# A change to a kernel

A Trainium2 kernel in Tile. Each change is traced through the code before it is run; then its result is given, and at the end why.

## The inputs

From the reference program:

~~~python
kernel_name = 'mk_adaln_attn_ffn_d1_seqx_r4_3b4c06'
~~~

The reference program's inputs, by name, type and shape:

~~~text
x: float32 [32, 64, 1024]
itok_B_0_2: int32 [32]
itok_B_0_7: int32 [32]
L0_cond_W: float32 [1024, 1024]
L0_cond_lora_A: float32 [5, 1024, 32]
L0_cond_lora_B_w: float32 [1024, 32]
L0_attn_w_qkv: float32 [1536, 1024]
L0_attn_b_qkv: float32 [1536]
L0_attn_w_o: float32 [1024, 1024]
L0_attn_b_o: float32 [1024]
L0_cond2_W: float32 [1024, 1024]
L0_cond2_Wr: float32 [8, 1024]
L0_cond2_A: float32 [8, 16, 1024]
L0_cond2_B: float32 [8, 1024, 16]
L0_ffn_W_base: float32 [1024, 1024]
L0_ffn_b_base: float32 [1024]
L0_ffn_W_router: float32 [8, 1024]
L0_ffn_A: float32 [8, 16, 1024]
L0_ffn_B: float32 [8, 1024, 16]
~~~

## The kernel

This version passes the check below. Parts that the changes do not touch are left out, as marked.

~~~python
import math
from contextlib import ExitStack
from functools import partial
import numpy as np
import concourse.bacc as bacc
import concourse.bass as bass
import concourse.tile as tile
from concourse import mybir
from concourse._compat import with_exitstack
from concourse.bass_utils import run_bass_kernel_spmd
F32 = mybir.dt.float32
I32 = mybir.dt.int32
# ... lines 13 to 15 left out
P = 128
D = 1024
KC = D // P
B, S = 32, 64
T = B * S
HD, NH, NKV = 32, 32, 8
E, R = 8, 16
NL, LR = 5, 32
TH = T // 2
BH = TH // S
NT = TH // P
NS = TH // 512
BS = 512 // S
WG = 256
NQ = D + 2 * NKV * HD
NF = D + E * R + E
# ... lines 32 to 64 left out
def block_kernel(ctx: ExitStack, tc: tile.TileContext, a, out: bass.AP):
    nc = tc.nc
    PSUM = bass.MemoryType.PSUM
    const = ctx.enter_context(tc.tile_pool(name="const", bufs=1))
    xp = ctx.enter_context(tc.tile_pool(name="xp", bufs=1))
    wp = ctx.enter_context(tc.tile_pool(name="wp", bufs=2))
    scratch = ctx.enter_context(tc.tile_pool(name="scratch", bufs=1, space=bass.MemoryType.DRAM))
# ... lines 72 to 78 left out
    def tmp(name):
        return tp.tile([P, 512], F32, tag="t", name=name)
    def small(name):
        return sm.tile([P, NT, E], F32, tag="small", name=name, bufs=12)
    late = {}
# ... lines 84 to 97 left out
    in_order.enter_context(
        tc.manual_schedule(
            engines={mybir.EngineType.SP, mybir.EngineType.PE, mybir.EngineType.DVE}
# ... lines 101 to 110 left out
    rows_of = const.tile([P, B], I32, tag="rows_of", name="rows_of")
# ... lines 112 to 129 left out
    H = KC // 2
# ... lines 131 to 167 left out
    def columns(name, pool, b, n, h=H):
        tiles = [pool.tile([P, h, 512], F32, tag=f"sum{j}", name=f"sum{j}_{name}") for j in range(4)]
# ... lines 170 to 178 left out
    class Group:
# ... lines 180 to 190 left out
        def right(self, x, kc):
# ... lines 192 to 196 left out
        def sum(self, x):
            return tmp(f"{self.name}_{x}")[:, : self.n]
        def mult(self, ps, left, right, first=False):
# ... lines 200 to 208 left out
        def more(self, ps, r, c):
# ... lines 210 to 215 left out
        def p1(self):
# ... lines 217 to 220 left out
        def p6(self):
# ... lines 222 to 230 left out
        def p7(self):
# ... lines 232 to 235 left out
        def out11(self):
            self.out(1, 1, self.z, self.add11)
        def p2(self):
# ... lines 239 to 244 left out
        def p3(self):
# ... lines 246 to 248 left out
        def p4(self):
# ... lines 250 to 260 left out
        def early(self):
            for step in self.EARLY:
                getattr(self, step)()
    class Quarter(Group):
        def sum(self, x):
            if x != "u1":
                self.pair = tmp(f"{self.name}_{x}")
            at = self.n if x == "u1" else 0
            return self.pair[:, at : at + self.n]
        def begin(self):
            self.p1()
            self.p6()
        def middle(self):
            for step in (self.p5, self.p2, self.p7, self.out11):
                step()
        def end(self):
            self.p4()
            self.p3()
    SEVEN = (
        *(("p1", "11", "11"), ("p6", "s2", "t2"), ("p2", "12", "21"), ("p7", "s3", "t3")),
        *(("p5", "s1", "t1"), ("p3", "s4", "22"), ("p4", "22", "t4")),
    )
    PRIOR = {"p6": "a", "p2": "a", "p7": "b", "p3": "b", "p4": "c"}
    KEPT = {"p1": "a", "p6": "b", "p7": "c", "p5": "z"}
    OUT = {"p2": (0, 0), "p3": (0, 1), "p4": (1, 0), "p5": (1, 1)}
    class RankGroup(Group):
        def __init__(self, name, w, s, t, out, rank, z_bank=group_bank):
            super().__init__(name, w, s, t, out, late=True)
            self.rank, self.z_bank = rank, z_bank
        def rows(self, ps, r, c, at):
            lhs, rhs = self.rank(r, c, slice(at * LR, (at + 1) * LR))
            nc.tensor.matmul(ps, lhs, rhs, start=False, stop=True, skip_group_check=True)
        def p5(self):
            self.z = self.z_bank(f"{self.name}_z")[:, : self.n]
            self.mult(self.z, "s1", "t1", True)
        def last_rows(self):
            self.rows(self.z, 0, 1, 3)
        def out01(self):
            self.out(0, 1, self.z, self.add01)
        def together(self, held=None):
            for at, (ps, r, c) in enumerate(((self.x, 0, 0), (self.y, 1, 0), (self.z, 1, 1))):
                self.rows(ps, r, c, at)
            if held is not None:
                held.last_rows()
            self.out11()
            self.out(0, 0, self.x, None)
            if held is not None:
                held.out01()
        def p4(self):
            self.mult(self.y, "22", "t4")
            self.out(1, 0, self.y, self.add10)
        def p3(self):
            self.mult(self.z, "s4", "22")
        def main(self, begun=0, held=None):
            steps = (
                *(self.p1, self.p6, self.p5, self.p7, self.p2),
                *(lambda: self.together(held), self.p4, self.p3),
            )
            for step in steps[begun:]:
                step()
    def load_w(from_, name):
        w = wp.tile([P, KC, WG], F32, tag="w", name=f"w_{name}")
# ... lines 323 to 340 stand in the diff
        n = BS // len(tiles)
        ps = ps_tile(f"h_{hf}_{s}")
        rows = tmp(f"rows_{hf}_{s}")
        def half(i):
            for b in range(BS):
                for g in range(4):
                    kc = i * 4 + g
                    nc.tensor.matmul(
                        ps[g * LR : (g + 1) * LR, b * S : (b + 1) * S],
                        tiles[b // n][:, b % n, kc * LR : (kc + 1) * LR],
                        x[kc][:, (s * BS + b) * S : (s * BS + b + 1) * S],
# ... lines 352 to 355 left out
            if i == 1:
                nc.scalar.mul(rows, ps, 0.5)
        def stacked():
            ps = ps_tile(f"low_{hf}_{s}")
            nc.tensor.matmul(ps, stack, rows, start=True, stop=True)
            nc.scalar.copy(low[:, s * 512 : (s + 1) * 512], ps)
        return lambda: half(0), lambda: half(1), stacked
    def new_low(hf):
        return hp.tile([P, TH], F32, tag="hw", name=f"low_{hf}")
    later = []
    def done_later():
        while later:
            later.pop(0)()
    cqkv = scratch.tile([P, KC, NQ], F32, tag="cqkv", name="cqkv")
    cffn = scratch.tile([P, KC, NF], F32, tag="cffn", name="cffn")
    cf7 = scratch.tile([P, 7, 8, 2, 2, P], F32, tag="cf7", name="cf7")
    FACTORS = ("s1", "s2", "11", "21", "12", "22", "s3", "s4")
    b1q = const.tile([P, NQ], F32, tag="b1q", name="b1q")
    b1d = const.tile([P, 5, P], F32, tag="b1d", name="b1d")
    b2s = scratch.tile([P, NF], F32, tag="b2s", name="b2s")
    wos = scratch.tile([P, 8, 4, 2, P], F32, tag="wos", name="wos")
    def differences(dst, src, n):
        v = src[:, : n * 2 * P].rearrange("p (g r o) -> p g r o", r=2, o=P)
        nc.gpsimd.tensor_sub(dst, v[:, :, 0, :], v[:, :, 1, :])
    with tc.tile_pool(name="gen", bufs=1) as gen:
        def low_rows(name, low, right, n, dst):
            for at in range(0, n, 512):
                m = min(512, n - at)
                ps = ps_tile(f"{name}_{at}")
                for kc in range(KC):
                    nc.tensor.matmul(
                        ps[:, :m], low[:, kc, :], right[:, kc, at : at + m],
                        start=kc == 0, stop=kc == KC - 1,
                    )
                rows = tmp(f"{name}o_{at}")
                nc.scalar.copy(rows[:, :m], ps[:, :m])
                nc.scalar.dma_start(dst[:, at : at + m], rows[:, :m])
        def rank_rows(name, low, right, n, dst):
            banks = {at: ps_tile(f"{name}_{at}") for at in range(0, n, 512)}
            def stacked(at, rows):
                ps = ps_tile(f"{name}s_{at}")
                nc.tensor.matmul(ps, stack, rows, start=True, stop=True)
                nc.scalar.copy(dst[:, at : at + 512], ps)
            def half(i):
                for at, ps in banks.items():
                    for g in range(4):
                        kc = i * H + g
                        nc.tensor.matmul(
                            ps[g * LR : (g + 1) * LR], low[:, kc, :], right[:, kc, at : at + 512],
                            start=i == 0, stop=i == 1,
                        )
                    if i == 1:
                        rows = tmp(f"{name}o_{at}")
                        nc.scalar.copy(rows, ps)
                        later.append(lambda at=at, rows=rows: stacked(at, rows))
            return lambda: half(0), lambda: half(1)
        def halves(right, n):
            return lambda kc, c: right[:, kc, c * n // 2 : (c + 1) * n // 2]
        def sums_of(name, right, n):
            t = Columns(halves(right, n), n // 2, H, [None] * 4)
            def make(*which):
                for j in which:
                    s = gen.tile([P, H, 512], F32, tag=f"sum{j}", name=f"sum{j}_{name}")
                    t.tiles[j] = [s[:, kc, :] for kc in range(H)]
                    for kc in range(H):
                        t.make(kc, (j,))
            return t, make
        def multiply(
            name, inner, t, n, dst, at, diagonal=False, first=(), order=None, after={}, kept=None
        ):
            h = n // 2
            ws, groups = list(first), {}
            which = (0, 1, 2, 3) if kept is None else (0, 2, 1, 3)
            def load(g):
                while len(ws) <= min(g, 3):
                    ws.append(load_w(a[inner][which[len(ws)]], f"{name}{len(ws)}"))
            def out(g, r, c, ps, add):
                o = tmp(f"{name}{g}{r}{c}")[:, :h] if kept is None else kept(g, r, c)
                if add is None:
                    nc.scalar.copy(o, ps)
                else:
                    nc.vector.tensor_add(o, ps, add)
# ... lines 438 to 440 left out
                if kept is None:
                    nc.scalar.dma_start(dst[:, g + r * H, at + c * h : at + (c + 1) * h], o)
            done = list(order) if order is not None else [(0, step) for step in Group.EARLY]
            done += [(g, step) for g in range(done[-1][0] + 1, 4) for step in Group.MAIN]
            for g, step in done:
                if g not in groups:
                    load(g + 1)
                    s = weight_sums(ws[g], f"{name}{g}")
                    groups[g] = Group(f"{name}{g}", ws[g], s, t, partial(out, g))
                getattr(groups[g], step)()
                if (g, step) in after:
                    after[g, step](ws[g])
        wq = gen.tile([P, KC, D], F32, tag="right", name="wq")
        wkv = gen.tile([P, KC, NQ - D], F32, tag="wkv", name="wkv")
        w3 = gen.tile([P, KC, D], F32, tag="right", name="w3")
        w3x = gen.tile([P, KC, NF - D], F32, tag="w3x", name="w3x")
        b1 = gen.tile([P, KC, LR], F32, tag="b1", name="b1")
        w0, w1 = (wp.tile([P, KC, WG], F32, tag="w", name=f"w_cq{g}") for g in range(2))
        first_half, second_half = slice(0, H), slice(H, KC)
        outs = [slice(r * P, (r + 1) * P) for r in range(2)]
        nc.sync.dma_start(w0[:, first_half, outs[0]], a["w1"][0, :, first_half, outs[0]])
        for c in range(2):
            cols = slice(c * D // 2, (c + 1) * D // 2)
            for kc in range(H):
# ... lines 465 to 468 left out
        nc.sync.dma_start(w0[:, first_half, outs[1]], a["w1"][0, :, first_half, outs[1]])
        nc.sync.dma_start(w0[:, second_half], a["w1"][0, :, second_half])
        for kc in range(H, KC):
# ... lines 472 to 476 left out
        t_cq = columns("cq", gen, halves(wq, D), 512)
        for j in range(3):
            for kc in range(H):
                t_cq.make(kc, (j,))
        t_ckv, make_ckv = sums_of("ckv", wkv, NQ - D)
        t_cf, make_cf = sums_of("cf", w3, D)
        first_pass = {}
# ... lines 484 to 490 stand in the diff
            first_pass["x"], first_pass["low"] = load_x(0), new_low(0)
        def first_ranks(s):
            *halves_of_ranks, stacked = ranks(0, s, first_pass["x"], first_pass[s], first_pass["low"])
            for step in halves_of_ranks:
                step()
            later.append(stacked)
            if s == 0:
                gather_first(1)
        def after_first_sum(w):
            done_later()
            for kc in range(H):
# ... lines 502 to 507 left out
        multiply(
            "cq", "w1", t_cq, D, cqkv, 0, first=(w0, w1),
            order=[
                *((0, "p1"), (1, "p1"), (0, "p2"), (1, "p2"), (0, "p6"), (0, "p5"), (0, "p7"), (1, "p6")),
                *((0, "out11"), (0, "p4"), (1, "p5"), (1, "p7"), (0, "p3"), (1, "out11"), (1, "p4"), (1, "p3")),
            ],
            after={
                (0, "p1"): lambda w: b1q_rows[0](),
                (0, "p2"): load_first,
                (0, "p6"): after_first_sum,
                (1, "p3"): load_kv,
                (2, "p7"): lambda w: first_ranks(0),
                (2, "p4"): lambda w: done_later(),
                (3, "p7"): lambda w: first_ranks(1),
                (3, "out11"): lambda w: make_ckv(0, 1, 2),
                (3, "p4"): lambda w: done_later(),
# ... lines 524 to 528 left out
        def load_w3(w):
            nc.sync.dma_start(w3, a["w3"][:, :, :D])
            nc.sync.dma_start(w3x, a["w3"][:, :, D:])
        multiply(
            "ckv", "w1", t_ckv, NQ - D, cqkv, D,
            after={
                (0, "p1"): lambda w: b1kv_rows[1](),
                (0, "p7"): lambda w: done_later(),
                (1, "p4"): load_w3,
                (3, "out11"): lambda w: make_cf(0, 1),
# ... lines 539 to 542 left out
        b2 = hp.tile([P, TH], F32, tag="hw", name="b2").rearrange("p (k o) -> p k o", o=P)
        nc.sync.dma_start(b2, a["b2"])
        def narrow(g, w):
            for r in range(2):
                ps = ps_tile(f"cx{g}{r}")
                for kc in range(KC):
                    nc.tensor.matmul(
                        ps[:, : NF - D], w[:, kc, r * P : (r + 1) * P], w3x[:, kc, :],
                        start=kc == 0, stop=kc == KC - 1,
                    )
                o = tmp(f"cx{g}{r}")[:, : NF - D]
                nc.scalar.copy(o, ps[:, : NF - D])
                nc.scalar.dma_start(cffn[:, (0, 2, 1, 3)[g] + r * H, D:], o)
        def wo_sums(*ns):
            for n in ns:
                wo = gen.tile([P, H, WG], F32, tag="w_os", name=f"w_os{n}")
                nc.sync.dma_start(wo, a["wo"][n % 4, :, n // 4 * H : (n // 4 + 1) * H, :])
                s = gen.tile([P, 4, 2, P], F32, tag="s_os", name=f"s_os{n}")
                weight_sums(wo, None, s)
                nc.gpsimd.dma_start(wos[:, n], s)
        cf = gen.tile([P, 2, 2, 2, 512], F32, tag="wkv", name="cf")
        at_of = {left: n for n, (_, left, _) in enumerate(SEVEN)}
        def block_of(left):
            r, k = int(left[0]) - 1, int(left[1]) - 1
            return [cf[:, i, k, r, :] for i in range(2)]
        sums_of_cf = {}
        def level_one(kappa, j, x, y, op):
            if kappa == 1 and j == 1:
                wide = gen.tile([P, H, 512], F32, tag="sum0", name="cfs1")
                spare.extend(wide[:, i, :] for i in range(4))
            s = [spare.pop() if spare else tmp(f"cfs{kappa}{j}{i}") for i in range(2)]
            for i in range(2):
                op(s[i], x[i], y[i])
            sums_of_cf[j] = s
        spare = []
        def level_two(kappa, left, x):
            def pairs(v):
                return v.rearrange("p (s o) -> p s o", s=2)
            a11, a21, a12, a22 = (pairs(v)[:, i] for v in x for i in range(2))
            s, t = (tmp(f"cft{kappa}{left}{i}") for i in range(2))
            s1, s2, s3, s4 = (pairs(v)[:, i] for v in (s, t) for i in range(2))
            nc.vector.tensor_add(s1, a21, a22)
            nc.vector.tensor_sub(s2, s1, a11)
            nc.vector.tensor_sub(s3, a11, a21)
            nc.vector.tensor_sub(s4, a12, s2)
            for at, two in enumerate((s, *x, t)):
                nc.sync.dma_start(
                    cf7[:, at_of[left], 2 * at : 2 * at + 2, kappa].rearrange("p s q o -> p s (q o)"),
                    pairs(two),
                )
        def levels(kappa):
            s = sums_of_cf
            v = nc.vector
            one, two = partial(level_one, kappa), partial(level_two, kappa)
            b11, b12, b21, b22 = (block_of(x) for x in ("11", "12", "21", "22"))
            return [
                lambda: one(1, b21, b22, v.tensor_add),
                lambda: two("22", b22),
                lambda: two("s1", s[1]),
                lambda: one(2, s[1], b11, v.tensor_sub),
                lambda: two("s2", s[2]),
                lambda: one(3, b11, b21, v.tensor_sub),
                lambda: two("11", b11),
                lambda: one(4, b12, s[2], v.tensor_sub),
                lambda: two("12", b12),
                lambda: two("s3", s[3]),
                lambda: two("s4", s[4]),
            ]
        steps = levels(0)
        def next_steps(n, *more):
            def do(w):
                for _ in range(n):
                    steps.pop(0)()
                for step in more:
                    step(w)
            return do
        def first_w(w):
            narrow(2, w)
            first_pass["w"] = load_w(cqkv[:, :, 4 * WG : 5 * WG], "qk04")
        multiply(
            "cf", "w2", t_cf, D, None, 0, diagonal=True, kept=lambda g, r, c: cf[:, g % 2, r, c, :],
            after={
                (0, "p1"): lambda w: (low_rows("b2x", b2, w3x, NF - D, b2s[:, D:]), wo_sums(0)),
                (0, "p7"): lambda w: wo_sums(1),
                (0, "p3"): lambda w: (narrow(0, w), wo_sums(2)),
                (1, "p6"): lambda w: wo_sums(3),
                (1, "p7"): lambda w: wo_sums(4),
                (1, "p4"): lambda w: (narrow(1, w), wo_sums(5)),
                (2, "p1"): next_steps(2),
                (2, "p6"): next_steps(2, lambda w: wo_sums(6)),
                (2, "p7"): next_steps(1),
                (2, "out11"): next_steps(2),
                (2, "p2"): next_steps(2),
                (2, "p3"): next_steps(1, lambda w: wo_sums(7)),
                (2, "p4"): next_steps(1, first_w),
                (3, "p4"): lambda w: narrow(3, w),
            },
        )
        for half in range(2):
            at = slice(half * 512, (half + 1) * 512)
            low_rows(f"b2f{half}", b2, w3[:, :, at], 512, b2s[:, at])
        for step in levels(1):
            step()
    late["logits"] = const.tile([P, KC, 32], F32, tag="wr", name="wr")
    nc.sync.dma_start(late["logits"], a["wr2"])
    in_order.close()
    def load_late():
        nc.sync.dma_start(late["logits"][:, :, E : 2 * E], cffn[:, :, NF - E :])
    def gates_of(n, hf, lgv, more):
        nm = f"r{n}_{hf}"
        def wide(v):
            return v.unsqueeze(2).to_broadcast([P, NT, E])
        def one(name):
            return sm.tile([P, NT], F32, tag="one", name=f"{name}{nm}", bufs=10)
        em = em8.unsqueeze(1).to_broadcast([P, NT, E])
        l1 = small(f"l1{nm}")
        nc.vector.tensor_add(l1, lgv, more)
        def first_max(lv, k):
            m = one(f"m{k}")
            nc.vector.tensor_reduce(m, lv, AX.X, ALU.max)
            eq = small(f"eq{k}{nm}")
            nc.vector.tensor_tensor(eq, lv, wide(m), ALU.is_equal)
            nc.vector.tensor_mul(eq, eq, em)
            i = one(f"i{k}")
            nc.vector.tensor_reduce(i, eq, AX.X, ALU.min)
            oh = small(f"oh{k}{nm}")
            nc.vector.tensor_tensor(oh, em, wide(i), ALU.is_equal)
# ... lines 670 to 672 left out
        nc.vector.scalar_tensor_tensor(l2, oh1, -3e38, l1, ALU.mult, ALU.add)
        m2, oh2 = first_max(l2, 2)
        e = one("e")
        nc.vector.tensor_sub(e, m2, m1)
        nc.scalar.activation(e, e, AF.Exp)
        g1 = one("g1")
        nc.vector.tensor_scalar(g1, e, 0.5, 0.5, ALU.mult, ALU.add)
        nc.vector.reciprocal(g1, g1)
        g2 = one("g2")
        nc.vector.tensor_mul(g2, g1, e)
        nc.vector.tensor_mul(oh1, oh1, wide(g1))
        nc.vector.tensor_mul(oh2, oh2, wide(g2))
        nc.vector.tensor_add(oh1, oh1, oh2)
        gates = late["pool"].tile([P, NT, E, R], F32, tag="gates", name=f"gates{nm}")
        nc.gpsimd.tensor_copy(gates, oh1.unsqueeze(3).to_broadcast([P, NT, E, R]))
        return gates
    def gates_turned(n, hf, gates):
        nm, turned = f"r{n}_{hf}", []
        for s in range(NS):
            gp = ps_tile(f"gp{nm}_{s}")
            for i in range(4):
                nc.tensor.transpose(
                    gp[:, i * P : (i + 1) * P],
                    gates[:, s * 4 + i, :, :].rearrange("p e r -> p (e r)"),
                    ident,
                )
            gs = tmp(f"gs{nm}_{s}")
            nc.scalar.copy(gs, gp)
            turned.append(gs)
        return turned
    def scaled(n, hf, h, gs):
        nm = f"r{n}_{hf}"
        both = hp.tile([P, TH], F32, tag="hw", name=f"hw{nm}")
        hw = [both[:, s * 512 : (s + 1) * 512] for s in range(NS)]
        for s in range(NS):
            nc.vector.tensor_mul(hw[s], h[s], gs[s])
# ... lines 709 to 734 stand in the diff
            return low.rearrange("p (b c t) -> p b c t", c=2, t=S)[:, :, c, :]
        k = act.tile([P, 2, BH, S], F32, tag="k", name=f"k_{hf}")
        v = act.tile([P, NT, NKV * HD], F32, tag="v", name=f"v_{hf}")
        def rope(oc, s, raw):
            bs = slice(s, BH, 2)
            dst = q[:, oc // 4, bs, oc % 4, :] if oc < KC else k[:, oc - KC, bs, :]
            c3 = cos.unsqueeze(1).to_broadcast([P, BS, S])
            s3 = sin.unsqueeze(1).to_broadcast([P, BS, S])
            t2 = tmp(f"t2_{hf}_{oc}_{s}")
            rv, t2v = by_sequence(raw), by_sequence(t2)
            nc.vector.stream_shuffle(t2, raw, [i ^ 1 for i in range(32)])
            nc.gpsimd.tensor_mul(rv, rv, c3)
            nc.vector.tensor_mul(t2v, t2v, s3)
            rotated()
            unfinished.append((dst, rv, t2v))
        unfinished = []
        def rotated():
            while unfinished:
                nc.vector.tensor_add(*unfinished.pop())
        def qk_pair(g, z_bank=group_bank):
            w = first_pass.pop("w", None)
            if w is None:
                w = load_w(cqkv[:, :, g * WG : (g + 1) * WG], f"qk{hf}{g}")
            def out(r, c, ps, add):
                oc = 2 * g + r
                raw = tmp(f"raw_{hf}_{oc}_{c}")
                bias = bqk[:, oc : oc + 1]
                if add is None:
                    nc.scalar.activation(raw, ps, AF.Identity, bias=bias)
                else:
                    nc.vector.scalar_tensor_tensor(raw, ps, bias, add, ALU.add, ALU.add)
                rope(oc, c, raw)
            def rank(r, c, rows):
                b = b1d[rows, g, :] if (r, c) == (0, 1) else b1q[rows, (2 * g + r) * P : (2 * g + r + 1) * P]
                return b, low_half(c)[rows]
            return RankGroup(f"qk{hf}{g}", w, weight_sums(w, f"qk{hf}{g}"), xt, out, rank, z_bank)
        begun = {}
        def v_ranks(*ts):
            for at, t in enumerate(ts):
                begun[t] = group_bank(f"v_{hf}_{t}")[:, :WG]
                rows = slice(at * LR, (at + 1) * LR)
                nc.tensor.matmul(
                    begun[t],
                    low[rows, t * P : (t + 1) * P],
                    b1q[rows, 5 * WG :],
# ... lines 780 to 783 left out
        def v_mult(t):
            for kc in range(KC):
                nc.tensor.matmul(
# ... lines 787 to 790 left out
                    stop=kc == KC - 1,
                    skip_group_check=True,
                )
        def v_out(t):
            nc.vector.tensor_add(v[:, t, :], begun.pop(t), bv)
        def scores(u):
            g, b0 = u // 4, u % 4 * 4
            sc = [ps_tile(f"sc_{hf}_{u}_{j}") for j in range(4)]
            for n in range(8):
                mp, b = n // 4, b0 + n % 4
                for j in range(4):
                    rows = slice(j * HD, (j + 1) * HD)
                    nc.tensor.matmul(
                        sc[j][:, n * S : (n + 1) * S],
                        q[rows, g, b, 2 * mp : 2 * mp + 2, :].rearrange("p m t -> p (m t)"),
                        k[rows, g, b, :],
# ... lines 807 to 811 left out
        def per_key(v):
            return v.rearrange("p (n t) -> p n t", t=S)
        def wide(v):
            return v.unsqueeze(2).to_broadcast([P, 8, S])
        def masked(u, sc=None, js=range(4)):
            sc = sc or scores(u)
            for j in js:
                e = ep.tile([P, 512], F32, tag="e", name=f"e_{hf}_{u}_{j}")
# ... lines 820 to 850 left out
        def values(u, turned, bank=ps_tile):
            g, b0 = u // 4, u % 4 * 4
            av = [bank(f"av_{hf}_{u}_{b}") for b in range(2)]
            for i in range(2):
                for j in range(4):
                    for b in range(2):
                        rows, head = slice(b * S, (b + 1) * S), 4 * g + j
# ... lines 858 to 869 left out
        pair = qk_pair(4)
# ... lines 871 to 880 left out
        for g in (0, 1):
            held, pair = pair, qk_pair(g, (ps_tile, group_bank)[g])
# ... lines 883 to 897 left out
        def o_sums(G, tiles, u0, u1):
            b0, b1 = 2 * (u0 % 4), 2 * (u1 - 1) % 8 + 2
# ... lines 900 to 907 left out
        def o_pairs(G, p, ws, t, banks):
# ... lines 909 to 911 left out
            def group(i):
# ... lines 913 to 917 left out
                def out_o(r, c, ps, add):
                    xo = x_half(g + r * H, c)
                    bias = bo[:, g + r * H : g + r * H + 1]
                    to, more = (xo, xo) if last or add is None else (by_sequence(add), by_sequence(add))
# ... lines 922 to 929 left out
        with tc.manual_schedule():
            rotated()
            pair, held = qk_pair(2), None
            for u in range(2):
# ... lines 934 to 947 left out
                if u == 0:
                    held, pair = g, qk_pair(3, ps_tile)
# ... lines 950 to 989 left out
            for u in range(4, 8):
                o = pairs[u - 4]
                ws = turned(u)
                o.p1()
# ... lines 994 to 1000 left out
                o.p6()
# ... lines 1002 to 1006 left out
                o.p7()
                if u < 6:
                    masked(u + 2, sc, range(2, 4))
                o.out11()
                o.p2()
# ... lines 1012 to 1016 left out
                o.p4()
                if u < 6:
                    maxima(u + 2, range(2, 4))
                o.p3()
# ... lines 1021 to 1024 left out
            pools.close()
            yp = scoped(f"sums_y{hf}", side="right")
            xt = columns(f"y{hf}", yp, x_half, 512)
            for p in range(2):
                for step in ("p1", "p6", "p5", "p7", "p2", "out11", "p4", "p3"):
                    for o in pairs:
                        getattr(o, step)()
                    if p == 1 and step in ("p5", "out11"):
# ... lines 1033 to 1038 stand in the diff
        b3 = fp.tile([P, D], F32, tag="b3", name=f"b3_{hf}")
        nc.sync.dma_start(b3, a["b3"])
        bd = fp.tile([P, 2, 10, P], F32, tag="bd", name=f"bd_{hf}")
        for kc in range(2, H):
            xt.make(kc)
        def right_of(right):
            if right[0] == "t":
                t = xt.whole[1 if right == "t4" else int(right[1]) - 1]
                return lambda kc, c: t[:, kc, c * 256 : (c + 1) * 256]
            k, c0 = int(right[0]) - 1, int(right[1]) - 1
            return lambda kc, c: x_half(k * H + kc, c0)[:, c * 4 : c * 4 + 4]
        def inner_columns(n):
            right = SEVEN[n][2]
            s = wp.tile([P, 2, 4, 2, P], F32, tag="s", name=f"s_f{hf}{n}")
            s = s.rearrange("p a b c o -> p (a b c o)").rearrange("p (j k o) -> p j k o", j=4, k=2)
            t = Columns(right_of(right), 256, 2, [[s[:, j, kc, :] for kc in range(2)] for j in range(4)])
            if right[0] == "t":
                whole = xt.whole[1 if right == "t4" else int(right[1]) - 1]
# ... lines 1057 to 1068 left out
        def logit_rows(c):
            rows = ps_tile(f"lgrows_{hf}_{c}")
            for kc in range(KC):
                at = kc % 4 * 32
                nc.tensor.matmul(
                    rows[at : at + 32],
                    late["logits"][:, kc, :],
# ... lines 1076 to 1079 left out
            rs = tmp(f"lgs_{hf}_{c}")
            nc.scalar.copy(rs, rows)
# ... lines 1082 to 1092 left out
        w = wp.tile([P, KC, WG], F32, tag="w", name=f"w_h{hf}")
# ... lines 1094 to 1096 left out
        def out_h(r, c, ps, add):
            h[r, c] = tmp(f"h{hf}{r}{c}")
            if add is None:
                nc.scalar.copy(h[r, c], ps)
            else:
                nc.vector.tensor_add(h[r, c], ps, add)
        experts_b = (b2f, b3)
        for i, b in enumerate(experts_b):
            bc = b[:, :D].rearrange("p (o c) -> p o c", c=P)
            nc.gpsimd.tensor_sub(bd[:, i, 0:4], bc[:, 0:4], bc[:, 4:8])
            nc.gpsimd.tensor_sub(bd[:, i, 4:6], bc[:, 0:2], bc[:, 2:4])
            nc.gpsimd.tensor_sub(bd[:, i, 6:8], bc[:, 4:6], bc[:, 6:8])
            nc.gpsimd.tensor_sub(bd[:, i, 8:10], bd[:, i, 4:6], bd[:, i, 6:8])
        hw, acc, ring = {}, {}, []
        def accumulator(x):
            pool, tag = {"a": (yp, "sum3"), "b": (fp, "b"), "c": (yp, "sum3"), "z": (yp, "sum2")}[x]
            acc[x] = pool.tile([P, 4, 512], F32, tag=tag, name=f"{x}_f{hf}")
        def quarter(n, q):
            step, _, _ = SEVEN[n]
            if len(ring) < 2:
                ring.append(wp.tile([P, KC, WG], F32, tag="w", name=f"w_f{hf}{q}"))
            w = ring[q].rearrange("p s (k o) -> p s k o", o=P)
            for part in (slice(0, 3), slice(4, 8)):
                nc.sync.dma_start(
                    w[:, part].rearrange("p s k o -> p (s k) o"),
                    cf7[:, n, part, :, q].rearrange("p s k o -> p (s k) o"),
                )
            prior, kept = acc.get(PRIOR.get(step)), acc.get(KEPT.get(step))
            r, c = OUT.get(step, (None, None))
            outs = {}
            def part(t, m, half):
                return t[:, 2 * q + m, half * 256 : (half + 1) * 256]
# ... lines 1129 to 1135 stand in the diff
                if kept is not None:
                    if add is None:
                        nc.scalar.copy(part(kept, m, half), ps)
                    else:
                        nc.vector.tensor_add(part(kept, m, half), ps, add)
                    return
                oc = 4 * r + q + 2 * m
                both = m in outs
                if not both:
                    outs[m] = tmp(f"o_{hf}_{oc}_{c}")
                o = outs[m][:, half * 256 : (half + 1) * 256]
                nc.vector.scalar_tensor_tensor(o, ps, bb[:, oc : oc + 1], add, ALU.add, ALU.add)
                if both:
                    nc.scalar.dma_start(out[oc, :, hf, c, :], outs[m])
            def extra(m, half):
                differs = (m, half) == (0, 1)
                for i, b in enumerate(experts_b):
                    if step == "p3":
                        lhs = bd[:, i, 8 + q if differs else q + 2 * m]
                    elif differs:
                        lhs = bd[:, i, 4 + 2 * r + q]
                    else:
                        oc = 4 * r + q + 2 * m
                        lhs = b[:, oc * P : (oc + 1) * P]
                    yield lhs, hw[i][c][:, half * 256 : (half + 1) * 256]
            group = Quarter(
                f"f{hf}{n}{q}",
                {name: w[:, i] for i, name in enumerate(FACTORS)},
                None, ts[n], out_f, extra if step in OUT else None, known, (group_bank, ps_tile)[q],
            )
            group.n_q = n, q
            return group
        def finish(group):
            group.end()
            n, q = group.n_q
            if SEVEN[n][0] == "p5":
                for m in range(2):
                    z, b, oc = (acc[x][:, 2 * q + m] for x in "zb"), None, 4 + q + 2 * m
                    z, b = z
                    nc.gpsimd.tensor_add(b, b, z)
                    o = tmp(f"o_{hf}_{oc}_1")
                    nc.vector.scalar_tensor_tensor(
# ... lines 1178 to 1184 stand in the diff
            for c in range(2):
                logits(c, rs[c])
            lgv = lg[:, : NT * 2 * E].rearrange("p (t n e) -> p t n e", n=2, e=E)
            lg3 = small(f"lg3_{hf}")
            nc.vector.tensor_copy(lg3, lgv[:, :, 1, :])
            gates2 = gates_of("2", hf, lgv[:, :, 0, :], lbias[:, hf * NT : (hf + 1) * NT, :])
            for step in ("p2", "p6", "p5", "p7", "out11"):
                getattr(group, step)()
            ts[0] = inner_columns(0)
            gs = gates_turned("2", hf, gates2)
            group.p4()
            group.p3()
            hw[0] = scaled("2", hf, [h[0, c] for c in range(2)], gs)
            last = None
            for n in range(7):
                step = SEVEN[n][0]
                if step in KEPT:
                    accumulator(KEPT[step])
                if n == 4:
# ... lines 1204 to 1223 stand in the diff
                                ps[:, t * E : (t + 1) * E],
                                hw[0][t // 4][:, t % 4 * P : (t % 4 + 1) * P],
                                b2f[:, NF - E :],
                                start=True,
                                stop=True,
                            )
                        gates3 = gates_of("3", hf, ps[:, : NT * E].rearrange("p (t e) -> p t e", e=E), lg3)
                        for c in range(2):
# ... lines 1232 to 1238 stand in the diff
        pools.close()
def _paired(w):
    return w.reshape(KC, P, 2, 4, P).transpose(3, 1, 0, 2, 4).reshape(4, P, KC, 2 * P)
def _chunked(w):
    return w.reshape(KC, P, -1).transpose(1, 0, 2)
def _by_member(w):
    s = w.shape[1:]
    return w.reshape(2, 4, 4, HD, *s).swapaxes(1, 2).reshape(-1, *s)
# ... lines 1247 to 1266 left out
):
    n = np.asarray
    wqkv, bqkv = n(L0_attn_w_qkv), n(L0_attn_b_qkv)
    rows = [_by_member(wqkv[:D]), wqkv[D:]]
    bias = np.concatenate([_by_member(bqkv[:D]), bqkv[D : D + 256], n(L0_attn_b_o), n(L0_ffn_b_base)])
    arrays = {
# ... lines 1273 to 1275 left out
        "index": np.concatenate(
            [
                np.tile(n(itok_B_0_2), (P, 1)),
                n(itok_B_0_7).reshape(2, 4, 2, 2).transpose(2, 0, 3, 1).reshape(2, B // 2).repeat(S, 0),
# ... lines 1280 to 1282 left out
        "xT": n(x).reshape(T, D).T.reshape(KC, P, T),
        "w1": _paired(n(L0_cond_W)),
        "a1": n(L0_cond_lora_A).reshape(NL, KC, P, LR).transpose(0, 2, 1, 3).reshape(NL * P, KC * LR),
        "b1": _chunked(n(L0_cond_lora_B_w)),
        "wqkv": _chunked(np.concatenate(rows).T),
# ... lines 1288 to 1291 left out
        "b2": _chunked(n(L0_cond2_B).transpose(1, 0, 2).reshape(D, E * R)),
        "w3": _chunked(
# ... lines 1294 to 1311 left out
~~~

## The check

Each version is built for the chip and then run in the instruction-level simulator with its race detector on. The run must end, and the outputs must be finite and agree with the reference within bounds. A version can fail by a data race, a semaphore race, a deadlock, NaN or inf, wrong values, a read of memory that it has not written, or a refusal by the build. The simulator fills memory that was never written with NaN and refuses most reads of bytes that still belong to an earlier tile. Tile gives a tile its slot at its first write; tiles of one tag take their slots in the order in which the code first writes them, while other ready work may be reordered; a deadlock over slots is found when the kernel is built.

## Change 1, to the kernel above

~~~diff
--- before.py
+++ after.py
@@ -323,18 +323,16 @@
         nc.sync.dma_start(w, from_)
         return w
     hp = ctx.enter_context(tc.tile_pool(name="hp", bufs=2))
-    def gathered(hf, s, new, n):
+    def gather(to, at):
+        nc.gpsimd.indirect_dma_start(
+            to, None, a["a1"], bass.IndirectOffsetOnAxis(ap=rows_of[:, at : at + 1], axis=0)
+        )
+    def gathered(s, new, n):
         tiles = []
         for b0 in range(0, BS, n):
-            t = new(f"a1_{hf}_{s}_{b0}")
+            t = new(f"a1_0_{s}_{b0}")
             for b in range(n):
-                at = hf * BH + s * BS + b0 + b
-                nc.gpsimd.indirect_dma_start(
-                    t[:, b, :],
-                    None,
-                    a["a1"],
-                    bass.IndirectOffsetOnAxis(ap=rows_of[:, at : at + 1], axis=0),
-                )
+                gather(t[:, b, :], s * BS + b0 + b)
             tiles.append(t)
         return tiles
     def ranks(hf, s, x, tiles, low):
@@ -484,7 +482,7 @@
         def gather_first(s):
             tags = iter(("w_os", "s_os"))
             first_pass[s] = gathered(
-                0, s, lambda name: gen.tile([P, 4, KC * LR], F32, tag=next(tags), name=name), 4
+                s, lambda name: gen.tile([P, 4, KC * LR], F32, tag=next(tags), name=name), 4
             )
         def load_first(w):
             b1q_rows[1]()
@@ -709,26 +707,26 @@
         return hw
     def scoped(name, bufs=1, side="left"):
         return pools.enter_context(tc.tile_pool(name=name, bufs=bufs, side=side, reuse_waits="tile"))
+    def new_q(hf):
+        return scoped(f"q{hf}").tile([P, 2, BH, 4, S], F32, tag="q", name=f"q_{hf}")
     for hf in range(2):
         x = first_pass["x"] if hf == 0 else load_x(hf)
         def x_half(kc, c, x=x):
             return x[kc].rearrange("p (b c t) -> p b c t", c=2, t=S)[:, :, c, :]
-        pools = ExitStack()
-        qp = scoped(f"q{hf}")
+        if hf == 0:
+            pools = ExitStack()
+            q = new_q(0)
+        else:
+            pools, q = next_pools, next_q
         act = scoped(f"act{hf}")
         ep = scoped(f"e{hf}", 8)
         attention, pools = pools, ExitStack()
         xt = all_column_sums(f"x{hf}", scoped(f"sums_x{hf}"), x_half, 512)
-        q = qp.tile([P, 2, BH, 4, S], F32, tag="q", name=f"q_{hf}")
         if hf == 0:
             low = first_pass["low"]
         else:
-            low = new_low(hf)
             a1 = q[:, 1].rearrange("p b m t -> p b (m t)")
-            tiles = []
-            for s in range(NS):
-                with tc.issue_after(late[f"gather{s}"].ins):
-                    tiles += gathered(hf, s, lambda name: a1[:, s * BS : (s + 1) * BS], BS)
+            tiles = [a1[:, s * BS : (s + 1) * BS] for s in range(NS)]
             steps = [ranks(hf, s, x, tiles[s : s + 1], low) for s in range(NS)]
             first_halves, second_halves, sums = zip(*steps)
         def low_half(c, low=low):
@@ -1033,6 +1031,13 @@
                         xt.make(("p5", "out11").index(step))
                 pairs = o_pairs(1, 1, wo1, ot, (group_bank, ps_tile))
             attention.close()
+        gathers = []
+        if hf == 0:
+            ffn_pools, pools = pools, ExitStack()
+            next_q = new_q(1)
+            next_pools, pools = pools, ffn_pools
+            for b in range(BH):
+                gathers.append(partial(gather, next_q[:, 1, b].rearrange("p m t -> p (m t)"), BH + b))
         late["pool"] = fp = scoped(f"ffn{hf}", side="right")
         b2f = fp.tile([P, NF], F32, tag="b2f", name=f"b2f_{hf}")
         nc.sync.dma_start(b2f, b2s)
@@ -1129,7 +1134,7 @@
             def known(m, half, add):
                 if prior is not None:
                     to = part(prior if kept is None else kept, m, half)
-                    late["sum"] = nc.gpsimd.tensor_add(to, part(prior, m, half), add)
+                    nc.gpsimd.tensor_add(to, part(prior, m, half), add)
             def out_f(m, half, ps, add):
                 if prior is not None:
                     add = part(prior if kept is None or add is None else kept, m, half)
@@ -1178,7 +1183,7 @@
                         o, z, bb[:, oc : oc + 1], acc["c"][:, 2 * q + m], ALU.add, ALU.add
                     )
                     nc.scalar.dma_start(out[oc, :, hf, 1, :], o)
-        with tc.manual_schedule(engines={mybir.EngineType.PE}):
+        with tc.manual_schedule(engines={mybir.EngineType.PE, mybir.EngineType.Pool}):
             rs = [logit_rows(c) for c in range(2)]
             group = Group(f"h{hf}", w, weight_sums(w, f"h{hf}"), xt, out_h)
             group.p1()
@@ -1204,20 +1209,19 @@
                     for kc in range(H):
                         t = by_sequence(xt.whole[1][:, kc, :])
                         nc.vector.tensor_sub(t, x_half(H + kc, 0), t)
-                for q in range(2):
-                    if (n, q) == (3, 0):
-                        late["gather0"] = late["sum"]
-                    if (n, q) == (5, 0):
-                        late["gather1"] = late["sum"]
-                    group = quarter(n, q)
+                for r in range(2):
+                    group = quarter(n, r)
                     group.begin()
+                    for _ in range((0, 2, 2, 2, 5, 3, 2)[n]):
+                        if gathers:
+                            gathers.pop(0)()
                     if last is not None:
                         finish(last)
                     group.middle()
-                    if q == 0 and n < 6:
+                    if r == 0 and n < 6:
                         ts[n + 1] = inner_columns(n + 1)
                     last = group
-                    if (n, q) == (0, 0):
+                    if (n, r) == (0, 0):
                         ps = ps_tile(f"lgx_{hf}")
                         for t in range(NT):
                             nc.tensor.matmul(
@@ -1232,7 +1236,7 @@
                             ps = ps_tile(f"hx_{hf}_{c}")
                             nc.tensor.matmul(ps, b2f[:, D : D + P], hw[0][c], start=True, stop=True)
                             nc.vector.tensor_add(h[1, c], h[1, c], ps)
-                    if (n, q) == (1, 0):
+                    if (n, r) == (1, 0):
                         gs = gates_turned("3", hf, gates3)
                         hw[1] = scaled("3", hf, [h[1, c] for c in range(2)], gs)
             finish(last)
~~~

### Trace

1. The diff in order.
- `gather(to, at)` replaces the inline indirect DMA, and `gathered` loses `hf`.
- `gather_first` calls the new signature.
- `new_q(hf)` opens pool `q{hf}` and makes tile `q`. For half 1, `pools, q = next_pools, next_q`.
- The half-1 branch drops `low = new_low(hf)`, the `issue_after` loop and the gather calls. `tiles` become views of `q[:, 1]`.
- After `attention.close()` in half 0, `next_q` is made and 16 gathers are queued in a list.
- `late["sum"]`, `late["gather0"]` and `late["gather1"]` go.
- The FFN block's manual schedule now also covers Pool.
- The loop variable `q` becomes `r`, and gathers are popped after `group.begin()`.

2. Gather indices. For half 0, `at = s * BS + b0 + b` equals the old value at `hf = 0`: s=0, b0=0, b=0 gives 0; s=1, b0=4, b=3 gives 8+4+3 = 15. For half 1, `BH + b` runs from 16 to 31 with BH = 1024/64 = 16, and `rows_of` has B = 32 columns. The destination `next_q[:, 1, b]` flattens 4×64 = 256 = KC*LR elements, the width of an `a1` row. Indices and shapes close.

3. Are all 16 gathers issued? The counts per trip are (0,2,2,2,5,3,2), each used for r = 0 and 1. After n=1 there are 4, after n=2 8, after n=3 12; at n=4, r=0, five are asked for and the last four are popped. The `if gathers` guard covers the rest, and in half 1 the list is empty. Every b of `q[:, 1]` is written before `ranks` reads it.

4. Does the renaming change a reader? `quarter(n, q)` has its own parameter, and `lgx` and the `(1, 0)` test use `r`. The rename keeps the outer `q` from becoming an integer, and the half-1 `q` comes from `next_q`. `late["gather0"]` has no printed reader left. Closed.

5. Pool nesting. `scoped` reads `pools` when called, so `new_q(1)` enters the fresh ExitStack saved as `next_pools`. Its side is left, after `attention.close()` removed q0, act0 and e0. `yp` and `fp` are on the right, so the half-0 `pools.close()` does not touch it. In half 1, `act1` and `e1` go above it and close with it as `attention`. The nesting closes.

6. Space. `q` takes 2·16·4·64·4 = 32 KiB per partition, now live during the half-0 FFN. It takes space just freed by attention pools of at least that size. The total cannot be formed because other allocations are left out.

7. Do the early gathers overwrite q0 while it is read? The pool carries `reuse_waits="tile"`, and the new tile is first written by a tracked DMA, so the dependency on earlier holders is Tile's. The attention readers precede the FFN and do not depend on these gathers. Closed.

8. Pool in code order. In the FFN block Pool runs `known` adds, the gates copies and the gathers as written. A gather needs `rows_of`, `a1` and the q1 slot, all earlier work. `gates3` is copied at (0,0), before any gather. No cycle starts here.

9. Who makes `low` for half 1? Half 0 binds `low = first_pass["low"]`, the tile `low_0`. The half-1 branch no longer binds it, though `steps = [ranks(hf, s, x, tiles[s : s + 1], low) ...]` and `low_half(c, low=low)` use it. No NameError follows, since the loop body is in one function and the name survives. Half 1 therefore writes and reads `low_0` again, through `nc.scalar.copy(low[:, s * 512 ...], ps)`, the rank rows and `v_ranks`. No rebinding is printed between.

10. Can `low_0` keep a slot that long? Its pool is `hp`, `bufs=2`, tag `"hw"`. First writes in code order are `low_0`, `b2`, `hwr2_0` (from `scaled("2", ...)`), and `hwr3_0` (from `scaled("3", ...)` at n=1, r=0). In the old code half 1 had its own tile from `new_low(1)` after these. Now `low_0` is released only after all its accessors, which include half 1.
- Slots: `low_0` in one, `b2` in the other.
- `b2` is finished after the `low_rows` calls, so its slot can go to `hwr2_0`.
- `hwr3_0` then needs a slot held by `low_0` or `hwr2_0`.

11. Can `hwr2_0` leave first? `extra` yields `hw[i][c]` for i = 0 and 1 in each OUT step: p2 (n=2), p5 (n=4), p3 (n=5), p4 (n=6). At p2 the PE, in manual order, needs `hw[1]`, which needs its slot; later trips still read `hw[0]`. So `hwr2_0` cannot be released before `hwr3_0` is written.

12. Could half 1 finish with `low_0` early, ahead of the half-0 FFN? Its `qk_pair` rank matmuls read `low_0`, and its groups need `load_w` tiles from `wp`, tag `"w"`, `bufs=2`. The FFN `ring` puts two `"w"` tiles ahead in code order, `ring.append(wp.tile(... tag="w", name=f"w_f{hf}{q}"))`, and uses them through n=6. The half-1 weights get slots only after that. Half 1's `ranks` also read gathers that Pool issues up to n=4. The cycle is: `hwr3_0` waits for `low_0`'s release, that waits for half-1 reads, those wait for the FFN to end, and the FFN waits for `hwr3_0`. If slots were taken strictly in turn, `hwr2_0` would meet the same wait sooner.

13. Forecast. The gathers, the early q pool and the rename trace clean. The decisive fault is the removed `low = new_low(hf)`: reuse of `low_0` pins one of two `"hw"` slots across the half-0 FFN, which needs both. Slot allocation should find this cycle while the kernel is built, before any value is computed. A less likely form is a complaint about access to a tile whose slot has passed on.

Verdict before the run: it deadlocks (chance of passing: 4 in 100).

### Result

The version deadlocked.

~~~text
DeadlockException: Deadlock detected!
Tile x4_1_4144 (needed by I-4152, InstDMACopy from kernel.py::95) is waiting for a slot of tag 'x4' of pool 'xp' (bufs=1); all of that tag's slots are held by x4_0_205.
Tile x5_1_4145 (needed by I-4153, InstDMACopy from kernel.py::95) is waiting for a slot of tag 'x5' of pool 'xp' (bufs=1); all of that tag's slots are held by x5_0_206.
Tile x6_1_4146 (needed by I-4154, InstDMACopy from kernel.py::95) is waiting for a slot of tag 'x6' of pool 'xp' (bufs=1); all of that tag's slots are held by x6_0_207.
Tile x7_1_4147 (needed by I-4155, InstDMACopy from kernel.py::95) is waiting for a slot of tag 'x7' of pool 'xp' (bufs=1); all of that tag's slots are held by x7_0_208.
Tile w_qk14_4191 (needed by I-4192, InstDMACopy from kernel.py::323) is waiting for a slot of tag 'w' of pool 'wp' (bufs=2); all of that tag's slots are held by w_f00_3449, w_f01_3527.
Tile hwr3_0_3617 (needed by I-3618, InstTensorTensor from kernel.py::706) is waiting for a slot of tag 'hw' of pool 'hp' (bufs=2); all of that tag's slots are held by hwr2_0_3445, low_0_217.
Tile s_f04_3798 (needed by I-3799, InstTensorTensor from kernel.py::148) is waiting for a slot of tag 's' of pool 'wp' (bufs=2); all of that tag's slots are held by s_f02_3594, s_f03_3700.
If the tiles on a line above must be live at the same time, raise bufs= for their tag or give some of them another tag.
  line 1311, in kernel: with tile.TileContext(nc) as tc:
~~~

## Trying a fix

Steps 9 to 12 found it: `hwr3_0_3617` waits for tag `hw` of pool `hp` (bufs=2), held by `hwr2_0_3445` and `low_0_217`. The removed `low = new_low(hf)` set it off; half 1 needs its own tile again. Raising `bufs` would leave `low_0` shared.

~~~diff
--- before.py
+++ after.py
@@ -726,4 +726,5 @@
             low = first_pass["low"]
         else:
+            low = new_low(hf)
             a1 = q[:, 1].rearrange("p b m t -> p b (m t)")
             tiles = [a1[:, s * BS : (s + 1) * BS] for s in range(NS)]
~~~

With `low_1` made in half 1, `low_0` can be released after half 0's attention, so `hwr2_0` and `hwr3_0` fit the two `hw` slots, and `low_1` follows them. The `x`, `w` and `s` lines of the message should then clear as consequences. The early gathers and the moved q pool stay. Remaining risks are a second cycle through the ordered Pool queue, or SBUF space, whose total rests on left-out lines. Chance of passing: 90 in 100.

The patched version passed the check.

The run confirms the restored line: the build ends, the outputs agree with the reference, and no second fault shows, in the Pool queue or in SBUF space. The patched version was not run on a chip. The patch cures the fault and takes back only the removal of `low = new_low(hf)`: the early gathers, the moved q pool and the Pool order stay. No other printed place needs the same mend.

## Why change 1 failed

A tile keeps its slot until its last accessor, so a tag whose `bufs` slots are all held stalls for good when the last accessor of every holder waits, directly or through other work, for the next tile's first write. The rule is Tile's, and the message's list of holders shows it at work. Before the change, `low = new_low(hf)` gave half 1 a tile of its own, and `low_0` had its last reader in half 0's attention.

On a chip. The build stops while the instructions are being ordered, so no program exists and nothing reaches a chip.

The trace in hindsight. The forecast was right. Steps 9 to 12 decided it and hold. The message adds a link that step 12 left out: `x4_1` to `x7_1` wait for half 0's x tiles. Step 6 rested on left-out lines, since the space total could not be formed; the patched version built, so the space suffices. The end of step 12 speaks only of slots taken strictly in turn; that case did not arise, since the message shows that `hwr2_0` did get a slot. The doubt in step 13 about access to a passed-on tile is settled: the build reports a deadlock. The patched version passed with the gathers, the early q pool and the rename as they were, which agrees with the steps that called them clean.

To carry over. When a change removes an assignment inside a Python loop, check whether the rest of the body still uses the name: a name that survives from the previous trip raises no error in Python, and can keep the old tile alive and hold a slot that later tiles of its tag need.
